# A change to a kernel

A Trainium2 kernel in raw Bass. Each change is traced through the code before it is run; then its result is given, and at the end why.

## The inputs

The reference program's inputs, by name, type and shape:

~~~text
L0_attn_x: float32 [1, 2048, 128]
L0_attn_wq: float32 [128, 128]
L0_attn_w_down: float32 [128, 64]
L0_attn_wk_up: float32 [64, 128]
L0_attn_wv_up: float32 [64, 128]
L0_attn_wo: float32 [128, 128]
L0_ffn_in_proj_w: float32 [384, 128]
L0_ffn_in_proj_b: float32 [384]
L0_ffn_out_proj_w: float32 [128, 128]
L0_ffn_out_proj_b: float32 [128]
L0_ffn_ln1_g: float32 [128]
L0_ffn_ln1_b: float32 [128]
L0_ffn_ln2_g: float32 [128]
L0_ffn_ln2_b: float32 [128]
L0_ffn_wg: float32 [128, 8]
L0_ffn_w1: float32 [8, 128, 512]
L0_ffn_b1: float32 [8, 512]
L0_ffn_w2: float32 [8, 512, 128]
L0_ffn_b2: float32 [8, 128]
~~~

## The kernel

This version passes the check below. Parts that the changes do not touch are left out, as marked.

~~~python
from contextlib import ExitStack
from dataclasses import dataclass
import numpy as np
import concourse.bass as bass
from concourse import mybir
from concourse.alu_op_type import AluOpType as ALU
ACT = mybir.ActivationFunctionType
AX = mybir.AxisListType.X
F32 = mybir.dt.float32
BF16 = mybir.dt.bfloat16
I32 = mybir.dt.int32
P = 128
D = 128
S = 2048
T = S // P
G = 4
GT = T // G
GW = GT * P
E = 8
FF = 512
FC = FF // P
CAP = S // E
H = 16
HD = D // H
NG = 4
GH = H // NG
PAGE = 32
PAGES = S // PAGE
EPS = 1e-5
SCALE = float(HD) ** -0.5
SAFE = 40.0
TINY = 1e-37
MASKED = -1e30
Q_PIECE = (2, 0, 0, 0, 1, 1)
K_PIECE = (0, 1, 0, 2, 0, 1)
HALF = P // 2
HALF_GW = GW // 2
PAIRS = H // 2
SHIFT_ROW = len(Q_PIECE) * HD
MASK_ROW = SHIFT_ROW + 3
PER_TILE = P // PAGE
USED = MASK_ROW + GT * (PER_TILE - 1)
VW = HD + 1
VC = 32
assert USED <= HALF
def score_units(c):
    whole = [(0, 1), (2, 3)]
    units = []
    for j in range(GT * c):
        units.append([[[(h, j, GW * c, GW, 0)] for h in pair] for pair in whole])
    j, q = GT * c, GW * c
    units.append([[[(h, j, q, 4 * P, 0)] for h in pair] for pair in whole])
    units.append([[[(h, j + 1, q + P, 3 * P, 0), (h, j + 3, q + 3 * P, P, 3 * P)] for h in pair] for pair in whole])
    units.append([[[(h, j + 2, q + 2 * P, 2 * P, 0), (h + 2, j + 2, q + 2 * P, 2 * P, 2 * P)] for h in (0, 1)]])
    return units
BLOCKS = [(c, g) for c in range(G) for g in range(NG)]
GROUPS = [(k, group) for k, (c, _) in enumerate(BLOCKS) for group in score_units(c)]
UNITS = [(k, m, banks) for m, (k, group) in enumerate(GROUPS) for banks in group]
FIRST_UNIT = [min(n for n, unit in enumerate(UNITS) if unit[1] == m) for m in range(len(GROUPS))]
LAST_UNIT = [max(n for n, unit in enumerate(UNITS) if unit[1] == m) for m in range(len(GROUPS))]
LAST_GROUP = [max(m for m, group in enumerate(GROUPS) if group[0] == k) for k in range(len(BLOCKS))]
TRIED = LAST_GROUP[NG - 1]
SLOTS = 3
PB = 8
OB = 2
AHEAD = SLOTS + 2
# ... lines 67 to 76 left out
TE = GT * E
EARLY = G - 1
PLAN = {
# ... lines 80 to 84 left out
EARLY_AT = [(min(m for m in range(len(GROUPS)) if GROUPS[m][0] == k) + int(word.split("@")[1]),
             (word[0], int(word[1:].split("@")[0]))) for k in PLAN for word in PLAN[k].split()]
EARLY_PE = [(m, step) for m, step in EARLY_AT if step[0] not in "SZ"]
EARLY_BANK = {step: 7 - GROUPS[m][0] % OB for m, step in EARLY_PE}
LAST_EARLY = {GROUPS[m][0]: step for m, step in EARLY_PE}
EXP_AFTER = {LAST_UNIT[m] + AHEAD + 1: i for m, (step, i) in EARLY_PE if step == "L"}
EARLY_POOL = ("X0 B0 P0 M0 C0 X1 B1 E0 P1 M1 C1 E1 E2 E3 Z0 V0 F0 X2 B2 E4 E5 P2 M2 C2 E6 E7 Z1 V1 F1 "
              "E8 E9 E10 E11 Z2 V2 F2")
ORDER = (
# ... lines 94 to 109 left out
START_WORK = 20
IDLE_WORK = {"C0": (12, 0), "O3": (0, 9), "A3": (0, 3), "P3": (0, 2), "C3": (0, 26), "L3": (0, 4), "R3": (0, 7),
             "K3": (0, 2), "B3": (0, 1)}
def steps(n, engine):
    return [(word[0], int(word[1:])) for word in ORDER[n][engine].split()]
def build(nc, a, out):
    with ExitStack() as ctx:
        def sb(name, shape, dt=F32):
            return ctx.enter_context(nc.sbuf_tensor(name, shape, dt))
        def sem(name):
            return ctx.enter_context(nc.semaphore(name))
        ps = ctx.enter_context(nc.psum_tensor("ps", [P, 8, 512], F32))
# ... lines 122 to 146 left out
        stats = sb("stats", [P, T, 6])
        mv = sb("mv", [P, T, 2])
        var_eps = sb("var_eps", [P, T])
        rstd = sb("rstd", [P, T])
        neg_mean = sb("neg_mean", [P, T])
        offset = sb("offset", [P, T])
        row_max = sb("row_max", [P, T])
# ... lines 154 to 160 left out
        def rows(k):
            return arena[:, S * k:S * (k + 1)].rearrange("p (t d) -> p t d", d=D)
# ... lines 163 to 165 left out
        y1T = arena[:, 4 * S:5 * S], trio[:, S:2 * S]
        prod, pair = ([v.rearrange("p (b n) -> p b n", b=2) for v in both] for both in
            ((arena[:, 10240:11264], trio[:, 2 * S:2 * S + 1024]), (arena[:, 12288:13312], trio[:, 2 * S + 1024:3 * S])))
        quad = [arena[:, at:at + 512].rearrange("p (b n) -> p b n", b=2) for at in (13312, 5120)]
        logit, expo, coef, ranked = ([arena[:, at + P * k:at + P * (k + 1)].rearrange("p (t e) -> p t e", e=E)
                                      for at in (13824, 5632)] for k in range(4))
        pexp = arena[:, 6144:14336].rearrange("p (b n) -> p b n", b=PB)
        rope = [arena[:, at:at + 1024].rearrange("p (k n) -> p k n", k=2) for at in (1024, 5120)]
        REST_SLOT = 5
# ... lines 175 to 210 left out
        top = sb("top", [P, P])
        topT = sb("topT", [GH * T, P])
        piece_dram = nc.dram_tensor("piece_dram", [2, G, len(Q_PIECE), HD, 2, PAIRS, GW], BF16).ap()
        shift_dram = nc.dram_tensor("shift_dram", [H, S], F32).ap()
        row_dram = nc.dram_tensor("row_dram", [H, S], BF16).ap()
        shift3_dram = nc.dram_tensor("shift3_dram", [3, H, S], BF16).ap()
        x_in = [sem(f"x_in{g}") for g in range(G)]
        w_in = [sem(f"w_in{e}") for e in range(E)]
        packed_in, row_in = ([sem(f"{n}{c}") for c in range(G)] for n in ("packed_in", "row_in"))
        wo_in = sem("wo_in")
        const_in, mha_in, route_in, fold_in, att_in, rope_in, template_in = (sem(n) for n in
            ("const_in", "mha_in", "route_in", "fold_in", "att_in", "rope_in", "template_in"))
        prep_pool, prep_dve, prep_act, prep_mm = (sem(n) for n in ("prep_pool", "prep_dve", "prep_act", "prep_mm"))
        ln_part, ln_stats, ln_var, ln_rstd, ln_offset, normed = ([sem(f"{n}_{kind}") for kind in ("rows", "ln1", "ln2", "attn")]
            for n in ("ln_part", "ln_stats", "ln_var", "ln_rstd", "ln_offset", "normed"))
        turned, copied = ([sem(f"{n}_{kind}") for kind in ("rows", "y1", "out", "attn")] for n in ("turned", "copied"))
        mha_mm, mha_read, logit_mm = sem("mha_mm"), sem("mha_read"), sem("logit_mm")
        max_ready, kept, high_mm, low_mm = (sem(n) for n in ("max_ready", "kept", "high_mm", "low_mm"))
        route, logit_sub, exp_ready, pick_ready, place_mm, coef_ready, coef_mm, coefT_ready = (sem(n) for n in
            ("route", "logit_sub", "exp_ready", "pick_ready", "place_mm", "coef_ready", "coef_mm", "coefT_ready"))
        xb_ready, bias_mm, bias_read = (sem(n) for n in ("xb_ready", "bias_mm", "bias_read"))
        high_ready, pair_ready, quad_ready, z_ready = (sem(n) for n in
            ("high_ready", "pair_ready", "quad_ready", "z_ready"))
        z_part, y1_rows, ones_row = sem("z_part"), sem("y1_rows"), sem("ones_row")
        x_new = [sem(f"x_new_{after}") for after in ("ffn0", "attn", "ffn1")]
        proj_mm, rope_part, rot_mm, high_piece, rest_ready, mid_piece, low_piece = (sem(n) for n in
            ("proj_mm", "rope_part", "rot_mm", "high_piece", "rest_ready", "mid_piece", "low_piece"))
        v_mm, v_ready, v_ones = (sem(n) for n in ("v_mm", "v_ready", "v_ones"))
        piece_out = [sem(f"piece_out{i}") for i in range(4)]
        max_in, max_mm, max_read, top_mm, top_ready, top_out = (sem(n) for n in
            ("max_in", "max_mm", "max_read", "top_mm", "top_ready", "top_out"))
        squared, norm_mm, bound, row_ready, within_mm, flag_ready, true_shift, branched = (sem(n) for n in
            ("squared", "norm_mm", "bound", "row_ready", "within_mm", "flag_ready", "true_shift", "branched"))
        row_out, last_row_out, shift_in, shift3_out, shift_out = (sem(n) for n in ("row_out", "last_row_out", "shift_in", "shift3_out", "shift_out"))
        names = "score_mm", "exp_done", "pv_done", "o_turned", "den_ready", "o_read", "den_floor"
        main = Pass(*(sem(n) for n in names), copied[2])
        again = Pass(*(sem(f"{n}_again") for n in names + ("out_turned",)))
        out_mm, stored, idle_ready = sem("out_mm"), sem("stored"), sem("idle_ready")
        block = ctx.enter_context(nc.Block())
        ROWS, LN1, LN2, ATTN = range(4)
        Y1, OUT = 1, 2
        CHAIN, BIAS, MISC = 4, 6, 7
        def cols(g):
            return slice(GW * g, GW * (g + 1))
        def bank_tiles(b):
            return ps[:, b, :].rearrange("p (t d) -> p t d", d=D)
        def rows_of(v, n=GT):
            return v.unsqueeze(1).to_broadcast([P, n, D])
        def group(g):
            return slice(GT * g, GT * (g + 1))
        def by_head(w):
            return w.rearrange("p (pair two d) -> p d two pair", two=2, d=HD)
        def by_half(w):
            return w.rearrange("p (d two pair) -> p d two pair", two=2, d=HD)
        def normed_groups(kind):
            return {ROWS: 0, LN2: G - 1}.get(kind, G)
        def chunk_of_two(v, g):
            return v[:, GT * (g % 2):GT * (g % 2 + 1), :]
        SMALL, MHA, ROUTE, FOLD = 4, 6, 4, 2
        PACK_DMAS, SHIFT_DMAS = 4, 2
        STORE_DMAS = len(set(Q_PIECE))
        BOUNDS, BOUND_LINE = 4, 3
        HELD = 3
        TEMPLATE_DMAS = 2
        ONE, TWO = 4, 5
        def packed_dmas(g):
            return PACK_DMAS + (TEMPLATE_DMAS if g == G - 1 else 0)
        def pair_of(w):
            return (0, 2, 6)[w % 3]
        @block.sync
        def _(sp):
            def load_x(g):
                sp.dma_start(x_tm[:, group(g), :],
                             a["x"][cols(g), :].rearrange("(t p) d -> p t d", p=P)).then_inc(x_in[g], 16)
            load_x(0)
# ... lines 286 to 311 left out
            def load_template(chunks, done):
                for half in range(2):
                    sp.dma_start(packed[HALF * half + SHIFT_ROW:HALF * half + USED, chunks, :, :, :],
                                 a["template"].bitcast(BF16)[:, chunks, :, :, :]).then_inc(done, 16)
            load_template(slice(0, G - 1), template_in)
            def load_packed(from_pairs, pairs, c, done):
                for side in range(2):
                    for half in range(2):
                        src = piece_dram[side, c, :, :, half, from_pairs, :].rearrange("b d p n -> (b d) p n")
                        sp.dma_start(packed[HALF * half:HALF * half + SHIFT_ROW, c, side, pairs, :], src).then_inc(done, 16)
# ... lines 322 to 371 left out
                                 shift_dram.rearrange("(p two) n -> two p n", two=2)[half]).then_inc(shift_in, 16)
                sp.wait_ge(top_mm, 1 + NG)
                for c in range(G):
                    load_packed(slice(0, GH // 2), slice(0, GH // 2), c, max_in)
                sp.wait_ge(max_in, 16 * (SHIFT_DMAS + G * PACK_DMAS * (NG + 1)))
                sp.wait_ge(true_shift, 4)
                sp.dma_start(shift3_dram.rearrange("k h n -> h k n"), shift3).then_inc(shift3_out, 16)
                sp.wait_ge(shift3_out, 16)
                for half in range(2):
                    at = HALF * half + SHIFT_ROW
                    for c in range(G):
                        sp.dma_start(packed[at:at + 3, c, 0, :, :],
                                     shift3_dram[:, PAIRS * half:PAIRS * (half + 1), cols(c)]).then_inc(shift_out, 16)
                sp.wait_ge(shift_out, 16 * 2 * G)
            for g in range(G):
                sp.wait_ge(x_new[2], g + 1)
                sp.dma_start(out[cols(g), :].rearrange("(t p) d -> p t d", p=P),
                             x_tm[:, GT * g:GT * (g + 1), :]).then_inc(stored, 16)
            sp.wait_ge(stored, 16 * G)
        @block.gpsimd
        def _(pool):
            def ln_rsqrt(kind, n, g):
                t, q, with_offset = group(g), G * n + g, g < normed_groups(kind)
                pool.wait_ge(ln_stats[kind], q + 1)
                pool.tensor_scalar(var_eps[:, t], mv[:, t, 1], EPS, None, ALU.add).then_inc(ln_var[kind], 1)
                if with_offset:
                    pool.tensor_scalar(neg_mean[:, t], mv[:, t, 0], -1.0, None, ALU.mult).then_inc(ln_offset[kind], 1)
                pool.wait_ge(ln_var[kind], q + 1)
                pool.tensor_tensor(rstd[:, t], var_eps[:, t], neg_half[:], ALU.pow).then_inc(ln_rstd[kind], 1)
                if with_offset:
                    pool.wait_ge(ln_rstd[kind], q + 1)
                    pool.wait_ge(ln_offset[kind], 2 * (normed_groups(kind) * n + g) + 1)
                    pool.tensor_tensor(offset[:, t], neg_mean[:, t], rstd[:, t], ALU.mult).then_inc(ln_offset[kind], 1)
            def add_bias(n, g):
                pool.wait_ge(x_new[1] if n else x_in[g], g + 1 if n else 16)
                pool.tensor_tensor(xb[n][:, group(g), :], x_tm[:, group(g), :], rows_of(lnb[:, 1, :]),
                                   ALU.add).then_inc(xb_ready, 1)
            def add_experts(n, t):
                k = T * n + t
                pool.wait_ge(pair_ready, k + 1)
                if t >= 2:
                    pool.wait_ge(z_ready, k - 1)
                q = quad[n][:, t % 2, :]
                pool.tensor_tensor(q, pair[n][:, t % 2, 0:2 * D], pair[n][:, t % 2, 2 * D:4 * D],
                                   ALU.add).then_inc(quad_ready, 1)
                pool.wait_ge(quad_ready, 2 * k + 1)
                pool.tensor_tensor(q[:, 0:D], q[:, 0:D], q[:, D:2 * D], ALU.add).then_inc(quad_ready, 1)
                pool.wait_ge(quad_ready, 2 * k + 2)
                if t % GT == 0:
                    pool.wait_ge(bias_read, G * n + t // GT + 1)
                pool.tensor_tensor(y[:, t, :], q[:, 0:D], base[:, t % (2 * GT), :], ALU.add).then_inc(z_ready, 1)
            def normalise(kind, n, g):
                pool.wait_ge(ln_offset[kind], 2 * (normed_groups(kind) * n + g) + 2)
                for t in range(GT * g, GT * (g + 1)):
                    ins = pool.tensor_scalar(y[:, t, :], y[:, t, :], rstd[:, t:t + 1], offset[:, t:t + 1], ALU.mult, ALU.add)
                ins.then_inc(normed[kind], 1)
            def scale_rows(n, g):
                q = G * n + g
                pool.wait_ge(normed[LN1], q + 1)
                pool.wait_ge(turned[Y1], q + 1)
                if q == 0:
                    pool.wait_ge(prep_dve, PREP_DVE)
                pool.tensor_tensor(y[:, group(g), :], y[:, group(g), :], rows_of(g1_rep[:]), ALU.mult).then_inc(y1_rows, 1)
            pool.memset(neg_half[:], -0.5).then_inc(prep_pool, 1)
            pool.wait_ge(prep_pool, 1)
            def feed_forward(n):
                for step, g in steps(n, "pool"):
                    if step == "X":
                        ln_rsqrt(ROWS, n, g)
                    elif step == "P":
                        ln_rsqrt(LN1, n, g)
                    elif step == "Z":
                        ln_rsqrt(LN2, n, g)
                    elif step == "F" and n == 0:
                        ln_rsqrt(ATTN, n, g)
                    elif step == "D":
                        pool.wait_ge(const_in, 16 * SMALL)
                        pool.tensor_scalar(lnb[:], lnb[:], 0.5, None, ALU.mult).then_inc(prep_pool, 1)
                        pool.wait_ge(prep_pool, 2)
                    elif step == "B":
# ... lines 452 to 468 left out
            for word in EARLY_POOL.split():
# ... lines 470 to 474 left out
                elif step == "P":
                    ln_rsqrt(LN1, 1, g)
                elif step == "M":
                    normalise(LN1, 1, g)
                elif step == "C":
                    scale_rows(1, g)
                elif step == "E":
                    add_experts(1, g)
                elif step == "Z":
                    ln_rsqrt(LN2, 1, g)
                elif step == "V":
                    normalise(LN2, 1, g)
                elif step == "F":
                    pool.wait_ge(normed[LN2], EARLY + g + 1)
                    pool.tensor_tensor(y[:, group(g), :], y[:, group(g), :], rows_of(lnb[:, 0, :]), ALU.mult).then_inc(z_part, 1)
                    pool.wait_ge(z_part, G + g + 1)
                    pool.wait_ge(xb_ready, G + g + 1)
                    pool.tensor_tensor(x_tm[:, group(g), :], y[:, group(g), :], xb[1][:, group(g), :],
                                       ALU.add).then_inc(x_new[2], 1)
            feed_forward(1)
        @block.scalar
        def _(act):
            def normalise(kind, n, g, src, dst):
                act.wait_ge(ln_offset[kind], 2 * (normed_groups(kind) * n + g) + 2)
                for t in range(GT * g, GT * (g + 1)):
                    ins = nc.scalar.activation(dst[:, t, :], src[:, t, :], ACT.Identity,
                                               bias=offset[:, t:t + 1], scale=rstd[:, t:t + 1])
                ins.then_inc(normed[kind], 1)
            def copy_turned(kind, n, g, bank, dst):
                act.wait_ge(turned[kind], G * n + g + 1)
                nc.scalar.activation(dst[:, cols(g)], ps[:, bank, :], ACT.Copy).then_inc(copied[kind], 1)
            def gate_exp(n, g):
                act.wait_ge(logit_sub, G * n + g + 1)
                nc.scalar.activation(expo[n][:, group(g), :], logit[n][:, group(g), :], ACT.Exp).then_inc(exp_ready, 1)
            def feed_forward(n):
                for step, g in steps(n, "act"):
                    q, bank = G * n + g, CHAIN + g % 2
                    if step == "A":
                        copy_turned(ROWS, n, g, bank, xT)
                    elif step == "M":
                        normalise(LN1, n, g, y, y)
                    elif step == "C":
                        act.wait_ge(route_in, 16 * ROUTE)
                        act.wait_ge(turned[Y1], q + 1)
                        nc.scalar.activation(y1T[n][:, cols(g)], ps[:, bank, :], ACT.Identity,
                                             bias=g1c[:, 1:2], scale=g1c[:, 0:1]).then_inc(copied[Y1], 1)
                    elif step == "L":
                        gate_exp(n, g)
                    elif step == "D":
                        act.wait_ge(prep_mm, 4 + g)
                        nc.scalar.activation(w12[:, 512 * g:512 * (g + 1)], ps[:, g, :], ACT.Copy).then_inc(prep_act, 1)
                    elif step == "K":
                        act.wait_ge(coef_mm, q + 1)
                        nc.scalar.activation(coefT[0:TE, g, :], ps[0:TE, MISC, P * (2 + g % 2):P * (3 + g % 2)],
                                             ACT.Copy).then_inc(coefT_ready, 1)
                    elif step == "E":
                        t, k = g, T * n + g
                        act.wait_ge(high_mm, k + 1)
                        act.wait_ge(coef_ready, G * n + t // GT + 1)
                        if t >= 2:
                            act.wait_ge(pair_ready, k - 1)
                        for e in range(E // 2, E):
                            cut = slice(D * (e - E // 2), D * (e - E // 2 + 1))
                            ins = nc.scalar.activation(prod[n][:, t % 2, cut], ps[:, t % 2, cut], ACT.Copy,
                                                       scale=coef[n][:, t, e:e + 1])
                        ins.then_inc(high_ready, 1)
                    elif step == "V":
                        normalise(LN2, n, g, y, y)
                    elif step == "S":
                        if g >= 2:
                            act.wait_ge(turned[ATTN], g - 1)
                        act.wait_ge(ln_offset[ATTN], 2 * g + 2)
                        for t in range(GT):
                            ins = nc.scalar.activation(xn[:, GT * (g % 2) + t, :], x_tm[:, GT * g + t, :], ACT.Identity,
                                                       bias=offset[:, GT * g + t:GT * g + t + 1],
                                                       scale=rstd[:, GT * g + t:GT * g + t + 1])
                        ins.then_inc(normed[ATTN], 1)
                    elif step == "T":
                        copy_turned(ATTN, n, g, ONE, xT)
                    elif step == "G":
                        w = g
                        act.wait_ge(rot_mm, w + 1)
                        if w in (4, 5):
                            act.wait_ge(piece_out[w % 4], 16 * STORE_DMAS)
                        elif w >= 6:
                            act.wait_ge(rope_part, 8)
                        nc.scalar.activation(piece[w][0], ps[:, pair_of(w) + 1, :], ACT.Copy).then_inc(high_piece, 1)
                        if w >= 2:
                            act.wait_ge(norm_mm, w - 1)
                        nc.scalar.activation(square[w % 2], ps[:, pair_of(w) + 1, :], ACT.Square).then_inc(squared, 1)
                    elif step == "I":
                        act.wait_ge(rest_ready, g + 1)
                        nc.scalar.activation(piece[g][1], rest[:, g % 2, :], ACT.Copy).then_inc(mid_piece, 1)
                    elif step == "Y":
                        act.wait_ge(v_mm, g + 1)
                        nc.scalar.activation(v_st[:, group(g), :, 0:HD],
                                             ps[:, ONE, :].rearrange("p (t h d) -> p t h d", h=H, d=HD),
                                             ACT.Copy).then_inc(v_ready, 1)
# ... lines 573 to 578 left out
            def exponentials(n, run):
                act.wait_ge(run.score_mm, n + 1)
                if n >= PB:
                    act.wait_ge(run.pv_done, UNITS[n - PB][1] + 1)
                at = 2 * (n % SLOTS)
                nc.scalar.activation(pexp[:, n % PB, :], ps[:, at:at + 2, :].rearrange("p b n -> p (b n)"), ACT.Exp,
                                     scale=SCALE).then_inc(run.exp_done, 1)
            for n in range(LAST_UNIT[TRIED] + AHEAD):
                if n == REST_SLOT:
                    act.wait_ge(low_piece, 2 * G)
                exponentials(n, main)
            act.wait_ge(flag_ready, 1)
            beyond_safe = act.value_load(flag[0:1, 0:1], min_val=0, max_val=H)
            with act.If(beyond_safe > 0):
                for n in range(LAST_UNIT[TRIED] + AHEAD):
                    exponentials(n, again)
                act.wait_ge(again.pv_done, TRIED + 1)
            for n in range(LAST_UNIT[TRIED] + AHEAD, len(UNITS)):
                exponentials(n, main)
                if n in EXP_AFTER:
                    gate_exp(1, EXP_AFTER[n])
            feed_forward(1)
        @block.vector
        def _(dve):
            def ln_stats_of(kind, n, g, src):
                for t in range(GT * g, GT * (g + 1)):
                    ins = dve.bn_stats(stats[:, t, :], src[:, t, :])
                ins.then_inc(ln_part[kind], 1)
                dve.wait_ge(ln_part[kind], G * n + g + 1)
                for t in range(GT * g, GT * (g + 1)):
                    ins = dve.bn_aggr(mv[:, t, :], stats[:, t, :])
                ins.then_inc(ln_stats[kind], 1)
            def by_expert(bank, bank_cols, g):
                return ps[:, bank, bank_cols + TE * g:bank_cols + TE * (g + 1)].rearrange("p (t e) -> p t e", e=E)
            def over_experts(v, g):
                return v[:, group(g)].unsqueeze(2).to_broadcast([P, GT, E])
            def add_attention(g, bank):
                dve.wait_ge(out_mm, g + 1)
                dve.tensor_tensor(x_tm[:, group(g), :], x_tm[:, group(g), :], bank_tiles(bank), ALU.add).then_inc(x_new[1], 1)
            def row_stats(n, g):
                dve.wait_ge(x_new[1] if n else x_in[g], g + 1 if n else 16)
                ln_stats_of(ROWS, n, g, x_tm)
            def add_mha(n, g, bank):
                q = G * n + g
                dve.wait_ge(mha_mm, q + 1)
                dve.wait_ge(ln_rstd[ROWS], q + 1)
                if n == 0:
                    dve.wait_ge(prep_dve, 3)
                for t in range(GT * g, GT * (g + 1)):
                    ins = dve.scalar_tensor_tensor(y[:, t, :], ps[:, bank, D * (t % GT):D * (t % GT + 1)],
                                                   rstd[:, t:t + 1], b_mha[:], ALU.mult, ALU.add)
                ins.then_inc(mha_read, 1)
                dve.wait_ge(mha_read, q + 1)
                ln_stats_of(LN1, n, g, y)
            def sub_max(n, g, bank):
                q, tt = G * n + g, group(g)
                dve.wait_ge(logit_mm, q + 1)
                dve.tensor_reduce(row_max[:, tt], by_expert(bank, 0, g), AX, ALU.max).then_inc(max_ready, 1)
                dve.wait_ge(max_ready, q + 1)
                dve.tensor_tensor(logit[n][:, tt, :], by_expert(bank, 0, g), over_experts(row_max, g),
                                  ALU.subtract).then_inc(logit_sub, 1)
            def pick_expert(n, g):
                q, tt = G * n + g, group(g)
                if n == 0:
                    dve.wait_ge(route_in, 16 * ROUTE)
                dve.wait_ge(exp_ready, q + 1)
                dve.tensor_reduce(row_sum[:, tt], expo[n][:, tt, :], AX, ALU.add).then_inc(route, 1)
                dve.scalar_tensor_tensor(ranked[n][:, tt, :], expo[n][:, tt, :], 1.0, rank[:, tt, :],
                                         ALU.is_ge, ALU.mult).then_inc(route, 1)
                dve.wait_ge(route, 4 * q + 2)
                dve.tensor_reduce(row_pick[:, tt], ranked[n][:, tt, :], AX, ALU.max).then_inc(route, 1)
# ... lines 650 to 653 left out
                dve.tensor_tensor(pick[:, tt, :], ranked[n][:, tt, :], over_experts(row_pick, g),
                                  ALU.is_equal).then_inc(pick_ready, 1)
            def keep_expert(n, g, bank):
                q, tt = G * n + g, group(g)
                dve.wait_ge(place_mm, q + 1)
                dve.wait_ge(pick_ready, 2 * q + 2)
                dve.scalar_tensor_tensor(pick[:, tt, :], by_expert(bank, P, g), float(CAP), pick[:, tt, :],
                                         ALU.is_le, ALU.mult).then_inc(kept, 1)
                dve.wait_ge(kept, q + 1)
                dve.tensor_tensor(coef[n][:, tt, :], pick[:, tt, :], over_experts(gate, g), ALU.mult).then_inc(coef_ready, 1)
                dve.wait_ge(coef_ready, q + 1)
            def add_rows(n, g, bank):
                q = G * n + g
                dve.wait_ge(bias_mm, q + 1)
                dve.wait_ge(y1_rows, q + 1)
                if g >= 2:
                    dve.wait_ge(z_ready, T * n + GT * (g - 1))
                dve.tensor_tensor(chunk_of_two(base, g), bank_tiles(bank), y[:, group(g), :], ALU.add).then_inc(bias_read, 1)
            def low_experts(n, t, bank):
                k = T * n + t
                dve.wait_ge(low_mm, k + 1)
                dve.wait_ge(high_ready, k + 1)
                if t >= 2:
                    dve.wait_ge(quad_ready, 2 * (k - 2) + 1)
                for e in range(E // 2):
                    ins = dve.scalar_tensor_tensor(pair[n][:, t % 2, D * e:D * (e + 1)], ps[:, bank, D * e:D * (e + 1)],
                                                   coef[n][:, t, e:e + 1], prod[n][:, t % 2, D * e:D * (e + 1)],
                                                   ALU.mult, ALU.add)
                ins.then_inc(pair_ready, 1)
            def out_stats(n, g):
                dve.wait_ge(z_ready, T * n + GT * (g + 1))
                ln_stats_of(LN2, n, g, y)
            def feed_forward(n):
                for step, g in steps(n, "dve"):
                    q, tt = G * n + g, group(g)
                    if step == "O":
                        add_attention(g, 2 + g % 2)
                    elif step == "1":
                        dve.memset(coefT[TE:TE + 1, :, :], 1.0).then_inc(ones_row, 1)
                    elif step == "X":
                        row_stats(n, g)
                    elif step == "W":
                        dve.wait_ge(mha_in, 16 * MHA)
                        dve.tensor_copy(bv_rep, bv.to_broadcast([P, D])).then_inc(prep_dve, 1)
                        dve.wait_ge(prep_mm, 2)
                        dve.tensor_tensor(w_mha[:], ps[:, BIAS, 0:D], ident[:], ALU.add).then_inc(prep_dve, 1)
                        dve.tensor_tensor(b_mha[:], ps[:, BIAS, D:2 * D], ob_rep, ALU.add).then_inc(prep_dve, 1)
                        dve.wait_ge(prep_mm, 3)
                        dve.tensor_copy(w_mha[:], ps[:, BIAS, 2 * D:3 * D]).then_inc(prep_dve, 1)
                    elif step == "P":
                        add_mha(n, g, CHAIN + g % 2)
                    elif step == "L":
                        sub_max(n, g, MISC)
# ... lines 707 to 710 left out
                    elif step == "D":
# ... lines 712 to 716 left out
                        dve.tensor_tensor(b12_cols, ps[:, 2, 0:E].unsqueeze(1).to_broadcast([P, GT, E]),
                                          b2_t.unsqueeze(1).to_broadcast([P, GT, E]), ALU.add).then_inc(prep_dve, 1)
                    elif step == "H":
                        dve.wait_ge(prep_mm, 7)
                        dve.wait_ge(const_in, 16 * SMALL)
                        dve.tensor_tensor(b12_big[:], ps[0:TE + 1, 2, P:2 * P].unsqueeze(1).to_broadcast([TE + 1, GT, D]),
                                          tile_is[:].unsqueeze(2).to_broadcast([TE + 1, GT, D]), ALU.mult).then_inc(prep_dve, 1)
                        dve.wait_ge(prep_mm, 8)
                        dve.wait_ge(att_in, 16 * 4)
# ... lines 726 to 736 left out
                    elif step == "J":
# ... lines 738 to 743 left out
                        for k, table in enumerate((cos, sin)):
                            dve.tensor_tensor(rope[w % 2][:, k, :], ps[:, pair_of(w), :], table[:, cols(w // 2)],
                                              ALU.mult).then_inc(rope_part, 1)
                    elif step == "I":
                        w = g
# ... lines 749 to 759 left out
                    elif step == "U":
# ... lines 761 to 763 left out
                        if w % 2 == 0:
# ... lines 765 to 767 left out
                            dve.wait_ge(bound, at + 2)
                            dve.tensor_scalar(line[:, c:c + 1], bound_k[:, c + 1:c + 2], -0.51, None, ALU.mult).then_inc(bound, 1)
                    elif step == "F":
                        if g < G - 1:
                            dve.wait_ge(normed[LN2], g + 1)
                            dve.tensor_tensor(y[:, tt, :], y[:, tt, :], rows_of(lnb[:, 0, :]), ALU.mult).then_inc(z_part, 1)
                            dve.wait_ge(z_part, q + 1)
                            dve.wait_ge(xb_ready, q + 1)
                            dve.tensor_tensor(x_tm[:, tt, :], y[:, tt, :], xb[n][:, tt, :], ALU.add).then_inc(x_new[0], 1)
                        else:
                            dve.wait_ge(ln_stats[LN2], q + 1)
                            for t in range(GT * g, GT * (g + 1)):
                                ins = dve.scalar_tensor_tensor(y[:, t, :], y[:, t, :], mv[:, t, 0:1], lnb[:, 0, :],
                                                               ALU.subtract, ALU.mult)
                            ins.then_inc(z_part, 1)
                            dve.wait_ge(z_part, q + 1)
                            dve.wait_ge(ln_rstd[LN2], q + 1)
                            dve.wait_ge(xb_ready, q + 1)
                            for t in range(GT * g, GT * (g + 1)):
                                ins = dve.scalar_tensor_tensor(x_tm[:, t, :], y[:, t, :], rstd[:, t:t + 1], xb[n][:, t, :],
                                                               ALU.mult, ALU.add)
                            ins.then_inc(x_new[2 * n], 1)
                        if n == 0:
                            dve.wait_ge(x_new[0], g + 1)
                            ln_stats_of(ATTN, n, g, x_tm)
            dve.memset(idle[:], 1.0).then_inc(idle_ready, 1)
            feed_forward(0)
            dve.wait_ge(bound, BOUNDS * G)
            dve.tensor_reduce(bound_q[:], longest[:, 1, :], AX, ALU.max).then_inc(bound, 1)
            dve.wait_ge(bound, BOUNDS * G + 1)
            dve.tensor_scalar(within[:], bound_q[:], bound_k[:, G:G + 1], 2 * SAFE / SCALE, ALU.add, ALU.is_le).then_inc(bound, 1)
            dve.wait_ge(within_mm, 1)
            dve.tensor_scalar(flag[:], ps[0:1, MISC, 0:1], 2.0, float(H), ALU.mult, ALU.add).then_inc(flag_ready, 1)
            def take_output(k, run):
                c, g = BLOCKS[k]
# ... lines 803 to 807 left out
                if k < NG:
                    dve.tensor_scalar(den[:], o_t[:, :, HD], TINY, None, ALU.max).then_inc(run.den_floor, 1)
                    dve.wait_ge(run.den_floor, k + 1)
                dve.reciprocal(den[:], den[:] if k < NG else o_t[:, :, HD]).then_inc(run.den_ready, 1)
# ... lines 812 to 814 left out
                dve.tensor_tensor(attn_n[:, :, HD * g:HD * (g + 1)], o_t[:, :, 0:HD],
                                  den[:].unsqueeze(2).to_broadcast([P, GW // VC, HD]), ALU.mult).then_inc(run.o_read, 1)
                if g == NG - 1:
                    dve.wait_ge(run.o_read, k + 1)
                    dve.transpose(oT[:, cols(c)], attn_n[:].rearrange("p t v -> p (t v)")).then_inc(run.out_turned, 1)
            def early(step, i):
# ... lines 821 to 833 left out
                elif step == "C":
# ... lines 835 to 838 left out
                    dve.tensor_scalar(y1T[1][:, cols(i)], ps[:, bank, :], g1c[:, 0:1], g1c[:, 1:2],
                                      ALU.mult, ALU.add).then_inc(copied[Y1], 1)
                elif step == "L":
                    sub_max(1, i, bank)
# ... lines 843 to 849 left out
                elif step == "H":
                    dve.wait_ge(high_mm, k + 1)
                    if i >= 2:
                        dve.wait_ge(pair_ready, k - 1)
                    for e in range(E // 2, E):
                        cut = slice(D * (e - E // 2), D * (e - E // 2 + 1))
                        ins = dve.tensor_scalar(prod[1][:, i % 2, cut], ps[:, bank, cut], coef[1][:, i, e:e + 1], None, ALU.mult)
                    ins.then_inc(high_ready, 1)
                elif step == "E":
# ... lines 859 to 863 left out
            with dve.If(beyond_safe > 0):
# ... lines 865 to 867 left out
                with dve.Fori(0, NG) as gg:
# ... lines 869 to 874 left out
                    dve.wait_ge(top_out, gg * 16 + 16)
                    dve.tensor_scalar(topT[:], ps[0:GH * T, 0, 0:P], -1.0, None, ALU.mult).then_inc(top_ready, 1)
                dve.wait_ge(shift_in, 16 * 2)
                dve.tensor_copy(shift3[:, 0, :], shift).then_inc(true_shift, 1)
# ... lines 879 to 895 left out
        def _(pe):
            def tile_of(rows, side, pair, t):
                return packed[rows, t // GT, side, pair, P * (t % GT):P * (t % GT + 1)]
            def by_tile(bank, g, lhs, rhs, done):
                for k in range(GT):
                    n = P * (GT * g + k)
                    ins = pe.matmul(ps[:, bank, D * k:D * (k + 1)], lhs[:, n:n + P], rhs, start=True, stop=True)
                ins.then_inc(done, 1)
            misc_read = {"L": logit_sub, "R": kept, "K": coefT_ready}
            misc_steps = [(step, G * n + g) for n in range(2) for step, g in steps(n, "pe") if step in misc_read]
            def misc_free(step, q):
                at = misc_steps.index((step, q))
                if at:
                    last, of = misc_steps[at - 1]
                    pe.wait_ge(misc_read[last], of + 1)
            def turn_rows(kind, g, src, bank):
                for k in range(GT):
                    ins = pe.transpose(ps[:, bank, P * k:P * (k + 1)], src[:, GT * g + k, :], ident[:])
                ins.then_inc(turned[kind], 1)
            def project_out(g, bank):
                pe.wait_ge(copied[OUT], g + 1)
                if g == 0:
                    pe.wait_ge(wo_in, 16 * GH)
                by_tile(bank, g, oT, wqo[:, 1, :], out_mm)
            def mha(n, g, bank):
                if n == 0:
                    pe.wait_ge(prep_dve, 4)
                pe.wait_ge(copied[ROWS], G * n + g + 1)
                by_tile(bank, g, xT, w_mha[:], mha_mm)
            def logits(n, g, bank):
                pe.wait_ge(copied[Y1], G * n + g + 1)
                if n == 0:
                    pe.wait_ge(route_in, 16 * ROUTE)
                for t in range(GT * g, GT * (g + 1)):
                    ins = pe.matmul(ps[:, bank, E * t:E * (t + 1)], y1T[n][:, P * t:P * (t + 1)], wg[:],
                                    start=True, stop=True)
                ins.then_inc(logit_mm, 1)
            def places(n, g, bank):
                pe.wait_ge(pick_ready, 2 * (G * n + g) + 1)
                first, end = GT * g, GT * (g + 1)
                pe.matmul(ps[:, bank, P + E * first:P + E * end], tri_bf[:, 0, :], pick_bf[:, E * first:E * end],
                          start=True, stop=False)
                for back in range(1, end):
                    at = max(first, back)
                    ins = pe.matmul(ps[:, bank, P + E * at:P + E * end], tri_bf[:, 1, :],
                                    pick_bf[:, E * (at - back):E * (end - back)], start=False, stop=(back == end - 1))
                ins.then_inc(place_mm, 1)
            def turn_coef(n, g, bank):
                pe.wait_ge(coef_ready, G * n + g + 1)
                pe.transpose(ps[0:TE, bank, P * (2 + g % 2):P * (3 + g % 2)],
                             coef[n][:, group(g), :].rearrange("p t e -> p (t e)"), ident[:]).then_inc(coef_mm, 1)
            def bias(n, g, bank):
                pe.wait_ge(coefT_ready, G * n + g + 1)
                pe.matmul(ps[:, bank, :], coefT[:, g, :], b12_big[:].rearrange("p t d -> p (t d)"),
                          start=True, stop=True).then_inc(bias_mm, 1)
            def experts(n, t, high, bank):
                pe.matmul(ps[:, bank, :], y1T[n][:, P * t:P * (t + 1)], w12[:, 512 * high:512 * (high + 1)],
                          start=True, stop=True).then_inc(high_mm if high else low_mm, 1)
            def keep_busy(count, bank=3):
                for _ in range(count):
                    pe.matmul(ps[:, bank, :], idle[:, 0:P], idle[:], start=True, stop=True)
            def feed_forward(n):
                for step, g in steps(n, "pe"):
# ... lines 959 to 1022 left out
                    elif step == "E":
# ... lines 1024 to 1030 left out
                        if t >= 2:
                            pe.wait_ge(pair_ready, k - 1)
                        experts(n, t, 0, 2 + t % 2)
                    elif step == "T":
                        if g == 1:
                            pe.wait_ge(copied[ATTN], g)
                        elif g >= 2:
                            pe.wait_ge(v_ready, g - 1)
                        pe.wait_ge(normed[ATTN], g + 1)
                        for k in range(GT):
                            ins = pe.transpose(ps[:, ONE, P * k:P * (k + 1)], xn[:, GT * (g % 2) + k, :], ident[:])
                        ins.then_inc(turned[ATTN], 1)
                    elif step == "J":
                        w = g
                        pe.wait_ge(copied[ATTN], w // 2 + 1)
                        if w == 0:
                            pe.wait_ge(high_ready, T)
                        elif w == 1:
                            pe.wait_ge(pair_ready, T)
                        elif w == 2:
                            pe.wait_ge(bias_read, G)
# ... lines 1052 to 1074 left out
                    elif step == "V":
                        pe.wait_ge(copied[ATTN], min(g + 2, G))
                        if g == G - 1:
                            pe.wait_ge(v_ready, g)
# ... lines 1079 to 1082 left out
            def slot_free(n):
                if n < 2:
                    pe.wait_ge(squared, 2 * G - 1 + n)
                    pe.wait_ge(rest_ready, 2 * G - 1 + n)
                else:
                    pe.wait_ge(v_ready, G)
                    pe.wait_ge(row_ready, G)
                    pe.wait_ge(bound, BOUNDS * G)
            def scores(n, run):
# ... lines 1092 to 1100 left out
                for i in range(len(banks[0])):
                    for b in range(2):
                        h, j, q, w, col = banks[b][i]
                        rows = slice(HALF * b, HALF * b + (USED if j >= GT * c else MASK_ROW))
                        pair = (GH * g + h) // 2
                        ins = pe.matmul(ps[:, 2 * (n % SLOTS) + b, col:col + w], tile_of(rows, 1, pair, j),
                                        packed[rows, c, 0, pair, q - GW * c:q - GW * c + w], start=True, stop=True,
                                        tile_position=(HALF * b, 0))
                ins.then_inc(run.score_mm, 1)
# ... lines 1110 to 1129 left out
            def early_read(step, i):
                done, count = {
                    "O": (x_new[1], i + 1), "A": (copied[ROWS], G + i + 1), "P": (mha_read, G + i + 1),
                    "C": (copied[Y1], G + i + 1), "L": (logit_sub, G + i + 1), "R": (kept, G + i + 1),
                    "K": (coefT_ready, G + i + 1), "B": (bias_read, G + i + 1), "H": (high_ready, T + i + 1),
                    "E": (pair_ready, T + i + 1)}[step]
                pe.wait_ge(done, count)
            def early(at, step, i):
# ... lines 1138 to 1162 left out
            def attend(groups, done, run):
                for m in groups:
                    for n in range(done, min(LAST_UNIT[m] + AHEAD, len(UNITS))):
                        scores(n, run)
                        done = n + 1
                    if m == 2 and run is main:
                        pe.wait_ge(bound, BOUNDS * G + 2)
                        pe.matmul(ps[0:1, MISC, 0:1], within[:], neg_half[0:H, 0:1], start=True, stop=True).then_inc(within_mm, 1)
                    values(m, run)
                    for at, (where, (step, i)) in enumerate(EARLY_PE):
                        if where == m:
                            early(at, step, i)
# ... lines 1175 to 1212 left out
PREP_MM, PREP_DVE = 8, 7
def bf16_bits(x):
    return (x.astype(np.float32).view(np.uint32) >> 16).astype(np.uint16)
def constants():
# ... lines 1217 to 1221 left out
    even = te // H % 2 == 0
    swap = np.where(even[:, None] & (te[None, :] == te[:, None] + H), 1.0, 0.0)
    swap -= np.where(~even[:, None] & (te[None, :] == te[:, None] - H), 1.0, 0.0)
    tile, page = np.arange(S) // P % GT, np.arange(S) % P // PAGE
    q_side = np.zeros((USED - SHIFT_ROW, S))
# ... lines 1227 to 1233 left out
    return {
        "ident": np.eye(P, dtype=np.float32),
        "centre": (np.eye(P) - 1.0 / D).astype(np.float32),
        "tri": bf16_bits(np.stack([np.triu(np.ones((P, P))), np.ones((P, P))], axis=1)),
        "tile_is": ((te[:TE + 1, None] // E == np.arange(GT)[None, :]) | (te[:TE + 1, None] == TE)).astype(np.float32),
        "rank": np.tile(E - np.arange(E, dtype=np.float32), T),
        "head_of": bf16_bits(te[:, None] % H == np.arange(H)[None, :]),
        "rope": rope,
        "swap": swap.astype(np.float32),
        "template": bf16_bits(np.repeat(np.stack([q_side, k_side], axis=1).reshape(-1, 2, G, GW).transpose(0, 2, 1, 3)[:, :, :, None],
                                        PAIRS, axis=3)),
    }
def kernel(**inputs):
# ... lines 1247 to 1263 left out
    a = {k: nc.dram_tensor(f"in_{k}", x.shape, mybir.dt.from_np(x.dtype), kind="ExternalInput").ap()
         for k, x in arrays.items()}
    out = nc.dram_tensor("out_rows", (S, D), F32, kind="ExternalOutput").ap()
# ... lines 1267 to 1270 left out
~~~

## The check

Each version is built for the chip and then run in the instruction-level simulator with its race detector on. The run must end, and the outputs must be finite and agree with the reference within bounds. A version can fail by a data race, a semaphore race, a deadlock, NaN or inf, wrong values, a read of memory that it has not written, or a refusal by the build. The simulator fills memory that was never written with NaN and refuses most reads of bytes that still belong to an earlier tile. The race detector takes semaphore waits and drains, with what follows from them, as order. Queue order serves between TensorE's matmuls and transposes, except in the row-tile case below; on another engine it does not order a compute instruction's write after an earlier compute instruction's read, whatever the distance. It also counts as data races, when nothing orders them, two engines on one PSUM bank and 32-partition quadrant, reads included; two matmuls from different row tiles of one tiling mode into one bank and quadrant; and two Pool instructions in which different Q7 cores both read or both write the same 16 partitions, the cores being counted from each operand's start partition. A wait on an engine's compute instruction covers its earlier compute instructions. Most reads of SBUF or PSUM bytes last written under another tensor's name are refused, padding included.

## Change 1, to the kernel above

~~~diff
--- before.py
+++ after.py
@@ -231,6 +231,7 @@
         xb_ready, bias_mm, bias_read = (sem(n) for n in ("xb_ready", "bias_mm", "bias_read"))
         high_ready, pair_ready, quad_ready, z_ready = (sem(n) for n in
             ("high_ready", "pair_ready", "quad_ready", "z_ready"))
+        half_ready = sem("half_ready")
         z_part, y1_rows, ones_row = sem("z_part"), sem("y1_rows"), sem("ones_row")
         x_new = [sem(f"x_new_{after}") for after in ("ffn0", "attn", "ffn1")]
         proj_mm, rope_part, rot_mm, high_piece, rest_ready, mid_piece, low_piece = (sem(n) for n in
@@ -392,15 +393,10 @@
         def _(pool):
             def ln_rsqrt(kind, n, g):
                 t, q, with_offset = group(g), G * n + g, g < normed_groups(kind)
-                pool.wait_ge(ln_stats[kind], q + 1)
-                pool.tensor_scalar(var_eps[:, t], mv[:, t, 1], EPS, None, ALU.add).then_inc(ln_var[kind], 1)
-                if with_offset:
-                    pool.tensor_scalar(neg_mean[:, t], mv[:, t, 0], -1.0, None, ALU.mult).then_inc(ln_offset[kind], 1)
                 pool.wait_ge(ln_var[kind], q + 1)
                 pool.tensor_tensor(rstd[:, t], var_eps[:, t], neg_half[:], ALU.pow).then_inc(ln_rstd[kind], 1)
                 if with_offset:
                     pool.wait_ge(ln_rstd[kind], q + 1)
-                    pool.wait_ge(ln_offset[kind], 2 * (normed_groups(kind) * n + g) + 1)
                     pool.tensor_tensor(offset[:, t], neg_mean[:, t], rstd[:, t], ALU.mult).then_inc(ln_offset[kind], 1)
             def add_bias(n, g):
                 pool.wait_ge(x_new[1] if n else x_in[g], g + 1 if n else 16)
@@ -408,20 +404,15 @@
                                    ALU.add).then_inc(xb_ready, 1)
             def add_experts(n, t):
                 k = T * n + t
-                pool.wait_ge(pair_ready, k + 1)
-                if t >= 2:
-                    pool.wait_ge(z_ready, k - 1)
                 q = quad[n][:, t % 2, :]
-                pool.tensor_tensor(q, pair[n][:, t % 2, 0:2 * D], pair[n][:, t % 2, 2 * D:4 * D],
-                                   ALU.add).then_inc(quad_ready, 1)
-                pool.wait_ge(quad_ready, 2 * k + 1)
-                pool.tensor_tensor(q[:, 0:D], q[:, 0:D], q[:, D:2 * D], ALU.add).then_inc(quad_ready, 1)
-                pool.wait_ge(quad_ready, 2 * k + 2)
+                pool.wait_ge(quad_ready, k + 1)
+                pool.tensor_tensor(q[:, 0:D], q[:, 0:D], q[:, D:2 * D], ALU.add).then_inc(half_ready, 1)
+                pool.wait_ge(half_ready, k + 1)
                 if t % GT == 0:
                     pool.wait_ge(bias_read, G * n + t // GT + 1)
                 pool.tensor_tensor(y[:, t, :], q[:, 0:D], base[:, t % (2 * GT), :], ALU.add).then_inc(z_ready, 1)
             def normalise(kind, n, g):
-                pool.wait_ge(ln_offset[kind], 2 * (normed_groups(kind) * n + g) + 2)
+                pool.wait_ge(ln_offset[kind], normed_groups(kind) * n + g + 1)
                 for t in range(GT * g, GT * (g + 1)):
                     ins = pool.tensor_scalar(y[:, t, :], y[:, t, :], rstd[:, t:t + 1], offset[:, t:t + 1], ALU.mult, ALU.add)
                 ins.then_inc(normed[kind], 1)
@@ -495,7 +486,7 @@
         @block.scalar
         def _(act):
             def normalise(kind, n, g, src, dst):
-                act.wait_ge(ln_offset[kind], 2 * (normed_groups(kind) * n + g) + 2)
+                act.wait_ge(ln_offset[kind], normed_groups(kind) * n + g + 1)
                 for t in range(GT * g, GT * (g + 1)):
                     ins = nc.scalar.activation(dst[:, t, :], src[:, t, :], ACT.Identity,
                                                bias=offset[:, t:t + 1], scale=rstd[:, t:t + 1])
@@ -543,7 +534,7 @@
                     elif step == "S":
                         if g >= 2:
                             act.wait_ge(turned[ATTN], g - 1)
-                        act.wait_ge(ln_offset[ATTN], 2 * g + 2)
+                        act.wait_ge(ln_offset[ATTN], g + 1)
                         for t in range(GT):
                             ins = nc.scalar.activation(xn[:, GT * (g % 2) + t, :], x_tm[:, GT * g + t, :], ACT.Identity,
                                                        bias=offset[:, GT * g + t:GT * g + t + 1],
@@ -608,6 +599,9 @@
                 for t in range(GT * g, GT * (g + 1)):
                     ins = dve.bn_aggr(mv[:, t, :], stats[:, t, :])
                 ins.then_inc(ln_stats[kind], 1)
+                dve.wait_ge(ln_stats[kind], G * n + g + 1)
+                dve.tensor_scalar(neg_mean[:, group(g)], mv[:, group(g), 0], -1.0, None, ALU.mult)
+                dve.tensor_scalar(var_eps[:, group(g)], mv[:, group(g), 1], EPS, None, ALU.add).then_inc(ln_var[kind], 1)
             def by_expert(bank, bank_cols, g):
                 return ps[:, bank, bank_cols + TE * g:bank_cols + TE * (g + 1)].rearrange("p (t e) -> p t e", e=E)
             def over_experts(v, g):
@@ -674,12 +668,17 @@
                 dve.wait_ge(low_mm, k + 1)
                 dve.wait_ge(high_ready, k + 1)
                 if t >= 2:
-                    dve.wait_ge(quad_ready, 2 * (k - 2) + 1)
+                    dve.wait_ge(quad_ready, k - 1)
                 for e in range(E // 2):
                     ins = dve.scalar_tensor_tensor(pair[n][:, t % 2, D * e:D * (e + 1)], ps[:, bank, D * e:D * (e + 1)],
                                                    coef[n][:, t, e:e + 1], prod[n][:, t % 2, D * e:D * (e + 1)],
                                                    ALU.mult, ALU.add)
                 ins.then_inc(pair_ready, 1)
+                dve.wait_ge(pair_ready, k + 1)
+                if t >= 2:
+                    dve.wait_ge(z_ready, k - 1)
+                dve.tensor_tensor(quad[n][:, t % 2, :], pair[n][:, t % 2, 0:2 * D], pair[n][:, t % 2, 2 * D:4 * D],
+                                  ALU.add).then_inc(quad_ready, 1)
             def out_stats(n, g):
                 dve.wait_ge(z_ready, T * n + GT * (g + 1))
                 ln_stats_of(LN2, n, g, y)
~~~

### Trace

1. The hunks in order.
 - Semaphores: adds `half_ready`.
 - Pool `ln_rsqrt`: drops the `ln_stats` wait, the `var_eps` and `neg_mean` writes, and the inner `ln_offset` wait.
 - Pool `add_experts`: drops the `pair_ready` and `z_ready` waits and the first quad add. It waits `quad_ready >= k + 1`, and its in-place add increments `half_ready`.
 - Pool and ACT `normalise`, ACT step "S": `ln_offset` is counted once per group instead of twice.
 - DVE `ln_stats_of`: waits for its own `ln_stats`, then writes `neg_mean` and `var_eps` and increments `ln_var`.
 - DVE `low_experts`: waits `quad_ready >= k - 1`. After `pair_ready` it waits for itself and for `z_ready`, then writes `quad`.

2. Space and legality. The printed semaphore lists add up to about 143, so one more stays far below the 256 that the Trainium skill's overview gives. No buffer is added. The new DVE instructions work on fp32 SBUF with the operand forms the file already uses, and `ALU.pow` stays on Pool. `quad` and `pair` are SBUF views over all partitions, so both inputs start in quadrant 0. That avoids the hang pattern of the Vector page.

3. `ln_offset` counts. Pool now makes one increment per group with an offset. LN1 has 4 groups per pass: (n=0, g=0) waits 1, (0,3) waits 4, (1,0) waits 5, (1,3) waits 8. LN2 has 3: (0,0) waits 1, (0,2) waits 3, (1,0) waits 4, (1,2) waits 6. Group 3 of LN2 takes the `scalar_tensor_tensor` branch in step F and needs no offset. ATTN waits 1 to 4. Only Pool increments this semaphore, and all three printed waits agree with it.

4. Is `neg_mean` visible to Pool, given that its DVE write carries no increment? The next DVE instruction writes `var_eps` and increments `ln_var`. A wait on it covers the earlier one, and Pool waits `ln_var >= q + 1` before either read. For ROWS (1,0) that is 5, after four DVE increments in pass 0. The producer is DVE alone. `rstd` is read in the offset product only after `pool.wait_ge(ln_rstd[kind], q + 1)`.

5. Does DVE read `mv` before `bn_aggr` has written it? The Vector page warns that the drain does not make a same-engine read safe. The line `dve.wait_ge(ln_stats[kind], G * n + g + 1)` stands between, and the four `bn_aggr` are covered by the last one's increment.

6. DVE now overwrites `var_eps` and `neg_mean`, which Pool reads. Could it do so too early?
 - ROWS to LN1: `add_mha` waits `ln_rstd[ROWS] >= q + 1`, which follows the pow. ROWS takes no offset, so nobody reads its `neg_mean`. The write-after-write on it is covered by the same chain, since Pool had waited for `ln_var`.
 - LN1 to LN2: `out_stats` waits `z_ready >= T * n + GT * (g + 1)`. This Pool instruction sits behind the LN1 pow and offset product of that group, because `bias_read` needs `y1_rows`, which needs `normed[LN1]`.
 - LN2 to ATTN, g = 0..2: step F waits `normed[LN2] >= g + 1`, whose producer waited for `ln_offset`. For g = 3 it waits `ln_rstd[LN2] >= 4`. The last `neg_mean` reader of group 3 is then LN1's, already covered by `z_ready`.
 - ATTN to ROWS of pass 1: `row_stats` waits for `x_new[1]`, after `out_mm`. Scores wait for `v_ready >= G` and `row_ready >= G`, which rest on all four `normed[ATTN]`, hence on `ln_offset[ATTN]`.

7. `mv` itself: DVE's new reads precede a later `bn_aggr` on the same group. Queue order alone would not order that write. The same waits as in step 6 do, since `ln_var` comes after both reads. Step F's own read of `mv` for g = 3 is followed by `z_part` and `x_new[0]` waits before ATTN statistics.

8. `quad_ready` now has one DVE increment per tile. Pool at k=0 waits 1, at k=5 waits 6, at k=31 waits 32. In `low_experts`, t=2 of pass 0 waits 1, t=15 waits 14, and t=2 of pass 1 waits 17. Each count is exactly the quad add that read the `pair` slot two tiles earlier, so the slot is free. `half_ready` runs 1 to 32 in step with k, on Pool only.

9. The quad add reads `pair` after `dve.wait_ge(pair_ready, k + 1)`. Does its write clash with Pool's use of slot t % 2? At t=2 it waits `z_ready >= 1`, at t=15 `z_ready >= 14`, in pass 1 at t=2 `z_ready >= 17`. That covers both the in-place add and the last read of `q` for tile t-2. At t < 2 the slot has no earlier user in its pass, and the passes use different ranges: 13312 and 5120 of `arena`.

10. The range 5120:5632 was part of `rope[1]`, whose users end before attention. DVE's pass-1 experts follow that. The range 13312:13824 lies in `pexp`, written by ACT after pass 0. The Pool reads and DVE writes precede `z_ready`, on which the attention input rests.

11. Can the new `z_ready` wait close a cycle? For t=2 DVE needs Pool to finish tile 0, which needs `bias_read >= 1`, made by DVE in `add_rows`. Formerly that was needed only at t=3, when `quad_ready` for tile 1 lay behind tile 0's z. So the deadline moves from tile 4g+3 to tile 4g+2. Elsewhere nothing tightens: at t=3, `EARLY_POOL` has C1 before E1, and both forms require Pool to reach E1. Whether B0 could sit between E2 and E3 is decided by `ORDER`, `PLAN` and `early`, which are left out. No printed line places it there. `add_rows` at g=2 waits `z_ready` for 4 tiles, satisfied once tile 3's quad add exists.

12. The LN chain adds no cycle, since DVE's two new writes depend only on DVE. PE bank reuse in the printed "E" step still goes by `pair_ready`, incremented before the new waits, and the quad add touches no PSUM.

13. No fault follows from the printed lines. The riskiest new access is DVE's write of `quad` over Pool's in-place slot, closed by `dve.wait_ge(z_ready, k - 1)`. The remaining doubt is the left-out ordering of B against E, a possible deadlock. The forecast is a pass.

Verdict before the run: it passes the check (chance of passing: 87 in 100).

### Result

The version passed the check. It also gave the right result on a Trainium2 chip.

## Why change 1 passed

A near version failed with a semaphore race:

~~~text
SemaphoreRace: DVE (I-2187) increments semaphore 184:quad_ready from 2 to 3 and is not ordered after Pool (I-411)'s wait for it >= 2, which can be met by Pool (I-409) (incremented it to 2) and also by this update: on hardware the wait may pass after either.
~~~

From that version to this one (the hunks that bear on the fault; 4 others are left out):

~~~diff
--- before.py
+++ after.py
@@ -232,4 +232,5 @@
         high_ready, pair_ready, quad_ready, z_ready = (sem(n) for n in
             ("high_ready", "pair_ready", "quad_ready", "z_ready"))
+        half_ready = sem("half_ready")
         z_part, y1_rows, ones_row = sem("z_part"), sem("y1_rows"), sem("ones_row")
         x_new = [sem(f"x_new_{after}") for after in ("ffn0", "attn", "ffn1")]
@@ -410,12 +406,12 @@
                 k = T * n + t
                 q = quad[n][:, t % 2, :]
-                pool.wait_ge(quad_ready, 2 * k + 1)
-                pool.tensor_tensor(q[:, 0:D], q[:, 0:D], q[:, D:2 * D], ALU.add).then_inc(quad_ready, 1)
-                pool.wait_ge(quad_ready, 2 * k + 2)
+                pool.wait_ge(quad_ready, k + 1)
+                pool.tensor_tensor(q[:, 0:D], q[:, 0:D], q[:, D:2 * D], ALU.add).then_inc(half_ready, 1)
+                pool.wait_ge(half_ready, k + 1)
                 if t % GT == 0:
                     pool.wait_ge(bias_read, G * n + t // GT + 1)
                 pool.tensor_tensor(y[:, t, :], q[:, 0:D], base[:, t % (2 * GT), :], ALU.add).then_inc(z_ready, 1)
             def normalise(kind, n, g):
-                pool.wait_ge(ln_offset[kind], 2 * (normed_groups(kind) * n + g) + 2)
+                pool.wait_ge(ln_offset[kind], normed_groups(kind) * n + g + 1)
                 for t in range(GT * g, GT * (g + 1)):
                     ins = pool.tensor_scalar(y[:, t, :], y[:, t, :], rstd[:, t:t + 1], offset[:, t:t + 1], ALU.mult, ALU.add)
@@ -670,5 +669,5 @@
                 dve.wait_ge(high_ready, k + 1)
                 if t >= 2:
-                    dve.wait_ge(quad_ready, 2 * (k - 2) + 1)
+                    dve.wait_ge(quad_ready, k - 1)
                 for e in range(E // 2):
                     ins = dve.scalar_tensor_tensor(pair[n][:, t % 2, D * e:D * (e + 1)], ps[:, bank, D * e:D * (e + 1)],
~~~

The easiest place to break was the `quad_ready` count once DVE took over the first expert add. In the near version DVE's add and Pool's in-place add both incremented it, and Pool waited `pool.wait_ge(quad_ready, 2 * k + 2)`. At k=0 that is 2. The message says Pool I-409 met it, and that DVE I-2187's update could too.

I-2187 is likely tile 1's quad add. At t=1 `low_experts` has neither a `quad_ready` nor a `z_ready` wait, so nothing keeps it behind Pool's wait or behind Pool I-409. DVE's two adds alone could then bring the count to 2 before Pool's in-place add completes, and the third add would read `q` too early (not run on a chip).

In this version `.then_inc(half_ready, 1)` takes Pool's increment away. Pool waits `quad_ready >= k + 1`, which only DVE feeds, and `half_ready >= k + 1`, which only Pool feeds. `low_experts` is recounted to `k - 1`: 1 at k=2, the add that read the same `pair` slot. The rule comes from the message: an increment that a wait did not count but that could also meet it must be ordered after that wait or after the increments that the wait counted.

In the original kernel both increments of `quad_ready` were Pool's, in its own order. The slot itself is guarded by `dve.wait_ge(z_ready, k - 1)`.

The trace in hindsight. The forecast was right. Step 8 decided it: one DVE increment per tile on `quad_ready`, with `half_ready` on Pool only. Its values 1, 14 and 17 recount correctly. Step 13 ranked the slot reuse higher than the shared count.
Step 2, "far below the 256": its count of 143 holds, but the message numbers `quad_ready` 184 while it is the 85th printed, so ids likely start at 100 and end near 243.
Step 11, "satisfied once tile 3's quad add exists": `z_ready >= 4` needs Pool's final add into `y` for tile 3.
Step 11's ordering of B against E rested on left-out lines; the pass settles that doubt for deadlock. Step 6's last link leaned on `scores`, partly left out.

To carry over. When one of several adds moves to another engine, check whether both engines still increment the same semaphore. If so, test each wait on it for another engine's increment that could meet it, and recount every wait after a split.
